# A change to a kernel

A Trainium2 kernel in Tile for eight cores. Each change is traced through the code before it is run; then its result is given, and at the end why.

## The inputs

From the reference program:

~~~python
kernel_name = 'mk_prb_d1_jaxref_r4_ee1492'
~~~

The reference program's inputs, by name, type and shape, before any split over the cores:

~~~text
L0_attn_x: bfloat16 [8, 1024, 256]
L0_attn_W1: bfloat16 [256, 1024]
L0_attn_b1: bfloat16 [1024]
L0_attn_W2: bfloat16 [256, 256]
L0_attn_b2: bfloat16 [256]
L0_attn_gamma: bfloat16 [256]
L0_attn_beta: bfloat16 [256]
L0_ffn_ln1_g: bfloat16 [256]
L0_ffn_ln1_b: bfloat16 [256]
L0_ffn_w1: bfloat16 [1024, 256]
L0_ffn_b1: bfloat16 [1024]
L0_ffn_ln2_g: bfloat16 [1024]
L0_ffn_ln2_b: bfloat16 [1024]
L0_ffn_w2: bfloat16 [256, 1024]
L0_ffn_b2: bfloat16 [256]
~~~

## The kernel

This version passes the check below.

~~~python
import concourse.tile as tile
import concourse.bass as bass
from concourse import mybir
from concourse.masks import make_identity
from concourse.libnrt import PhysicalAddress
from concourse.replica_groups import get_dma_mask_from_physical, logical_to_physical_core_id
F32 = mybir.dt.float32
BF = mybir.dt.bfloat16
I32 = mybir.dt.int32
ALU = mybir.AluOpType
ACTF = mybir.ActivationFunctionType
AX = mybir.AxisListType
EPS = 1e-5
GROUP = [list(range(8))]
def input_shard_spec():
    return {"L0_attn_x": (("core_a", "core_b", "hbm"), None, None)}
def kernel(tc, ins, outs):
    with tc.manual_schedule(engines={mybir.EngineType.PE, mybir.EngineType.Activation, mybir.EngineType.DVE,
                                    mybir.EngineType.Pool, mybir.EngineType.SP}):
        _kernel(tc, ins, outs)
def _kernel(tc, ins, outs):
    nc = tc.nc
    P = 128
    x_d = ins["L0_attn_x"]
    out_v = outs[0].rearrange("r (p j) d -> p r (j d)", p=P)
    with (
        tc.tile_pool(name="cst", bufs=1) as cst,
        tc.tile_pool(name="wrk", bufs=4) as wrk,
        tc.tile_pool(name="big", bufs=1) as big,
        tc.tile_pool(name="att", bufs=4) as attp,
        tc.tile_pool(name="evr", bufs=2) as evp,
        tc.tile_pool(name="psu", bufs=2, space=bass.MemoryType.PSUM) as psu,
        tc.tile_pool(name="psa", bufs=1, space=bass.MemoryType.PSUM) as psa,
        tc.tile_pool(name="psm", bufs=1, space=bass.MemoryType.PSUM) as psm,
    ):
        def misc(shape, dt=F32):
            return psm.tile(shape, dt, name="misc")
        x_sb = cst.tile([P, 8, 256], BF, name="x_sb")
        xv = x_d[0].rearrange("(p j) d -> p j d", p=P)
        W1_sb = cst.tile([P, 2, 1024], BF, name="W1_sb")
        W1v = ins["L0_attn_W1"].rearrange("(c p) e -> p c e", p=P)
        vo = {}
        off = 0
        for nm in ("L0_attn_gamma", "L0_attn_beta", "L0_ffn_ln1_g",
                   "L0_ffn_ln1_b", "L0_ffn_ln2_g", "L0_ffn_ln2_b", "L0_ffn_b1"):
            vo[nm] = off
            off += ins[nm].shape[0] // P
        vecs = cst.tile([off, P], BF, name="vecs")
        def vload(eng, nm):
            n = ins[nm].shape[0] // P
            eng.dma_start(out=vecs[vo[nm]:vo[nm] + n, :], in_=ins[nm].rearrange("(a b) -> a b", b=P))
        nc.sync.dma_start(out=x_sb[:, 0:2, :], in_=xv[:, 0:2, :])
        nc.scalar.dma_start(out=x_sb[:, 2:4, :], in_=xv[:, 2:4, :])
        nc.sync.dma_start(out=W1_sb[:, :, 512:1024], in_=W1v[:, :, 512:1024])
        b1r = cst.tile([8, P], BF, name="b1r")
        nc.scalar.dma_start(out=b1r[:], in_=ins["L0_attn_b1"].rearrange("(a b) -> a b", b=P))
        bv_pad = cst.tile([P, 256], BF, name="bv_pad")
        nc.vector.memset(bv_pad[:], 0.0)
        ones_bf = cst.tile([P, 512], BF, name="ones_bf")
        nc.vector.memset(ones_bf[:], 1.0)
        nc.sync.dma_start(out=W1_sb[:, :, 256:512], in_=W1v[:, :, 256:512])
        nc.sync.dma_start(out=bv_pad[0:1, :], in_=ins["L0_attn_b1"].rearrange("(a b) -> a b", a=1)[:, 256:512])
        nc.sync.dma_start(out=x_sb[:, 4:8, :], in_=xv[:, 4:8, :])
        for nm in vo:
            vload(nc.sync, nm)
        for c in range(2):
            nc.sync.dma_start(out=W1_sb[:, c, 0:256], in_=W1v[:, c, 0:256])
        w1_sb = cst.tile([P, 8, 256], BF, name="w1_sb")
        w1v = ins["L0_ffn_w1"].rearrange("(c p) d -> p c d", p=P)
        for c in range(0, 8, 2):
            nc.sync.dma_start(out=w1_sb[:, c:c + 2, :], in_=w1v[:, c:c + 2, :])
        w2_sb = cst.tile([P, 2, 1024], BF, name="w2_sb")
        w2v = ins["L0_ffn_w2"].rearrange("(c p) h -> p c h", p=P)
        for c in range(2):
            nc.sync.dma_start(out=w2_sb[:, c, :], in_=w2v[:, c, :])
        W2_sb = cst.tile([P, 2, 256], BF, name="W2_sb")
        W2v = ins["L0_attn_W2"].rearrange("(c p) d -> p c d", p=P)
        for c in range(2):
            nc.sync.dma_start(out=W2_sb[:, c, :], in_=W2v[:, c, :])
        b2_bc = cst.tile([P, 2, 256], BF, name="b2_bc")
        for i, nm in enumerate(("L0_attn_b2", "L0_ffn_b2")):
            nc.sync.dma_start(out=b2_bc[:, i, :], in_=ins[nm].rearrange("(a b) -> a b", a=1).to_broadcast([P, 256]))
        dum = cst.tile([P, 1], F32, name="dum")
        epst = cst.tile([P, 1], F32, name="epst")
        nc.vector.memset(epst[:], EPS)
        epsy = cst.tile([P, 1], F32, name="epsy")
        nc.vector.memset(epsy[:], EPS * 2.0 ** 20)
        nc.scalar.preload_act_table(ACTF.Sqrt)
        pidx = cst.tile([P, 1], I32, name="pidx")
        nc.gpsimd.iota(pidx[:], pattern=[[0, 1]], base=0, channel_multiplier=1)
        mhalf = cst.tile([P, 8], F32, name="mhalf")
        nc.gpsimd.memset(mhalf[:], -0.5)
        ident = cst.tile([P, P], BF, name="ident")
        make_identity(nc, ident[:])
        vpad = cst.tile([P, 8, 2304], BF, name="vpad")
        masks = cst.tile([P, 2], F32, name="masks")
        pbit = cst.tile([P, 1], I32, name="pbit")
        warm = misc([P, 512])
        def warm_up(n):
            for _ in range(n):
                nc.tensor.matmul(warm[:], lhsT=ones_bf[:, 0:P], rhs=ones_bf[:], start=True, stop=True)
        warm_up(7)
        W2c = cst.tile([P, 2, 257], BF, name="W2c")
        W2f = cst.tile([P, 8, 257], BF, name="W2f")
        c256 = cst.tile([P, P], BF, name="c256")
        c1024 = cst.tile([P, P], BF, name="c1024")
        cmean = cst.tile([P, P], F32, name="cmean")
        def vzero(lo, hi):
            nc.gpsimd.memset(vpad[:, lo:hi, :].rearrange("p a b -> p (a b)").bitcast(F32), 0.0)
        def late_consts():
            nc.vector.tensor_scalar(pbit[:], pidx[:], 27, 31, op0=ALU.logical_shift_left, op1=ALU.logical_shift_right)
            nc.vector.tensor_copy(masks[:, 1:2], pbit[:])
            nc.vector.tensor_scalar(masks[:, 0:1], masks[:, 1:2], -1.0, 1.0, op0=ALU.mult, op1=ALU.add)
        late_consts()
        vzero(0, 2)
        vzero(2, 4)
        def later_consts():
            vzero(4, 6)
            nc.gpsimd.memset(c256[:], 1.0 / 256)
            nc.gpsimd.memset(c1024[:], 1.0 / 1024)
            nc.gpsimd.memset(cmean[:], 1.0 / 262144)
            nc.gpsimd.memset(W2c[:, :, 256:257], 1.0)
            nc.gpsimd.memset(W2f[:, :, 256:257], 1.0)
        mv = cst.tile([P, 8, 2], F32, name="mv")
        r1 = cst.tile([P, 8], F32, name="r1")
        r12 = cst.tile([P, 8], F32, name="r12")
        xn = cst.tile([P, 8, 256], BF, name="xn")
        xnT = cst.tile([P, 4, 2, 256], BF, name="xnT")
        b1T = cst.tile([P, 8], F32, name="b1T")
        vT = cst.tile([P, off], F32, name="vT")
        def vcol(nm, i):
            return vT[:, vo[nm] + i: vo[nm] + i + 1]
        def ln_stat(j):
            st = wrk.tile([P, 6], F32, name="bst")
            nc.vector.bn_stats(st[:], x_sb[:, j, :])
            nc.vector.bn_aggr(mv[:, j, :], st[:])
        def ln_r(j0, nj):
            ve = wrk.tile([P, 4], F32, name="ve")
            nc.gpsimd.tensor_scalar(ve[:, 0:nj], mv[:, j0:j0 + nj, 1], EPS, None, op0=ALU.add)
            nc.gpsimd.tensor_tensor(r1[:, j0:j0 + nj], ve[:, 0:nj], mhalf[:, 0:nj], op=ALU.pow)
        def ln_x(j):
            nc.vector.tensor_scalar(xn[:, j, :], x_sb[:, j, :], mv[:, j, 0:1], r1[:, j:j + 1],
                                    op0=ALU.subtract, op1=ALU.mult)
        def ln_r_act(j0, nj):
            sd = wrk.tile([P, 2], F32, name="sd")
            nc.scalar.activation(sd[:, 0:nj], mv[:, j0:j0 + nj, 1], ACTF.Sqrt, bias=epst[:], scale=1.0)
            return sd
        def bn(j):
            st = wrk.tile([P, 6], F32, name="bst")
            nc.vector.bn_stats(st[:], x_sb[:, j, :])
            return st
        def agg(j, st):
            nc.vector.bn_aggr(mv[:, j, :], st[:])
        sd = []
        for j in range(2):
            agg(j, bn(j))
            sd.append(ln_r_act(j, 1))
        nc.scalar.activation(dum[:], epst[:], ACTF.Silu, scale=1.0)
        for j in range(2):
            nc.vector.reciprocal(r1[:, j:j + 1], sd[j][:, 0:1])
            ln_x(j)
        def tp_tile(j, tp):
            for c in range(2):
                o = (2 * c + j % 2) * P
                nc.tensor.transpose(tp[:, o:o + P], xn[:, j, c * P:(c + 1) * P], ident[:])
        def tp_pair(jj, tp):
            for j in (2 * jj, 2 * jj + 1):
                tp_tile(j, tp)
        def tp_evac(jj, tp):
            nc.vector.tensor_copy(xnT[:, jj, :, :].rearrange("p c t -> p (c t)"), tp)
        tp0 = psa.tile([P, 1024], BF, name="av")
        tp1 = psu.tile([P, 3, 1024], BF, name="u")
        for j in range(2):
            tpj = tp0[:, 0:256] if j == 0 else tp1[:, 0, 0:256]
            for c in range(2):
                nc.tensor.transpose(tpj[:, c * P:(c + 1) * P], xn[:, j, c * P:(c + 1) * P], ident[:])
            nc.vector.tensor_copy(xnT[:, 0, :, j * P:(j + 1) * P], tpj.rearrange("p (c t) -> p c t", c=2))
            if j == 0:
                tpb = misc([P, 8], BF)
                nc.tensor.transpose(tpb[:], b1r[:], ident[0:8, 0:8])
                nc.vector.tensor_copy(b1T[:], tpb[:])
        st2 = bn(2)
        st3 = bn(3)
        agg(2, st2)
        agg(3, st3)
        ln_r(2, 2)
        later_consts()
        qT = cst.tile([P, 2, 1024], BF, name="qT")
        kT = cst.tile([P, 2, 1024], BF, name="kT")
        km = cst.tile([P, 2, 2, 1024], BF, name="km")
        uT = cst.tile([P, 2, 1024], BF, name="uT")
        PROJ = {"q": (qT, 512), "k": (kT, 768), "u": (uT, 0)}
        def proj_mm(o, nm, c, t0, n):
            base = PROJ[nm][1]
            for kc in range(2):
                rhs = xnT[:, t0 // 256, kc, :] if n == 256 else xnT[:, t0 // 256:t0 // 256 + 2, kc, :]
                nc.tensor.matmul(o[:, 0:n], lhsT=W1_sb[:, kc, base + c * P: base + (c + 1) * P], rhs=rhs,
                                 start=kc == 0, stop=kc == 1)
        def proj_evac(src, nm, c, t0, n):
            dst, base = PROJ[nm]
            nc.scalar.activation(dst[:, c, t0:t0 + n], src, ACTF.Silu, bias=b1T[:, base // P + c:base // P + c + 1], scale=1.0)
            if nm == "k":
                for par in range(2):
                    nc.vector.tensor_scalar(km[:, c, par, t0:t0 + n], kT[:, c, t0:t0 + n],
                                            masks[:, par:par + 1], None, op0=ALU.mult)
        def v_tile(o, j):
            for kc in range(2):
                nc.tensor.matmul(o, lhsT=xnT[:, j // 2, kc, (j % 2) * P:(j % 2 + 1) * P], rhs=W1_sb[:, kc, 256:512],
                                 start=kc == 0, stop=False)
            nc.tensor.matmul(o, lhsT=ones_bf[:, 0:P], rhs=bv_pad[:], start=False, stop=True)
        def v_bank(pt, j0):
            for i in range(2):
                v_tile(pt[:, i * 256:(i + 1) * 256], j0 + i)
        def v_evac(pt, j0):
            src = pt.rearrange("p (b h e) -> p b h e", b=2, e=16)
            dst = vpad[:, j0:j0 + 2, :].rearrange("p j (h f) -> p j h f", f=144)[:, :, :, 0:16]
            nc.scalar.activation(dst, src, ACTF.Silu, scale=1.0)
        def side_unit(nm, c, t0, n):
            st = {}
            def S():
                st["pt"] = misc([P, 512])
                proj_mm(st["pt"], nm, c, t0, n)
            def A():
                proj_evac(st["pt"][:, 0:n], nm, c, t0, n)
            return dict(S=S, A=A, V=None, att=False, side=True, s=110 + n * 1.03, a=145 + n / 1.2)
        def v_unit(j0):
            st = {}
            def S():
                st["pt"] = misc([P, 512])
                v_bank(st["pt"], j0)
            def A():
                v_evac(st["pt"][:], j0)
            return dict(S=S, A=A, V=None, att=False, side=True, s=900, a=480)
        def proj_unit(*items):
            st = {}
            def S():
                pt = st["pt"] = psu.tile([P, 3, 512], F32, name="u")
                for bank, it in enumerate(items):
                    if it[0] == "v":
                        v_bank(pt[:, bank, :], it[1])
                    else:
                        proj_mm(pt[:, bank, :], *it)
            def A():
                pt = st["pt"]
                i = 0
                while i < len(items):
                    it = items[i]
                    if it[0] == "v":
                        v_evac(pt[:, i, :], it[1])
                        i += 1
                    else:
                        nm, c, t0, n = it
                        k = i + 1
                        while k < len(items) and items[k][0:3] == (nm, c, t0 + n):
                            n += items[k][3]
                            k += 1
                        proj_evac(pt[:, i:k, :].rearrange("p a b -> p (a b)")[:, 0:n], nm, c, t0, n)
                        i = k
            runs = []
            for it in items:
                if it[0] != "v" and runs and runs[-1][0] != "v" and it[0:3] == (runs[-1][0], runs[-1][1], runs[-1][2] + runs[-1][3]):
                    runs[-1] = runs[-1][0:3] + (runs[-1][3] + it[3],)
                else:
                    runs.append(it)
            return dict(S=S, A=A, V=None, att=False,
                        s=110 + sum(790 if it[0] == "v" else it[3] * 1.03 for it in items),
                        a=sum(480 if it[0] == "v" else 145 + it[3] / 1.2 for it in runs))
        s12 = cst.tile([P, 4], F32, name="s12")
        wq1 = cst.tile([P, 2, 1024], BF, name="wq1")
        wq2 = cst.tile([P, 8, 256], BF, name="wq2")
        xc = cst.tile([P, 8, 256], F32, name="xc")
        hT = cst.tile([P, 2, 1024], BF, name="hT")
        gT = cst.tile([P, 8, 1024], BF, name="gT")
        F_sb = cst.tile([P, 8, 258], F32, name="F_sb")
        wt1 = cst.tile([P, 8, 256], BF, name="wt1")
        wt2 = cst.tile([P, 2, 1024], BF, name="wt2")
        wg2 = w1_sb
        wga = cst.tile([P, 2, 256], BF, name="wga")
        cv = cst.tile([P, 256], F32, name="cv")
        ghs = cst.tile([P, 4], F32, name="ghs")
        rs = [cst.tile([P, 4], F32, name="rs%d" % i) for i in range(2)]
        thr = cst.tile([P, 4], F32, name="thr")
        def rowsum(w, i, hh):
            nc.vector.tensor_reduce(rs[i][:, hh:hh + 1], w[:, hh * 512:(hh + 1) * 512], axis=AX.X, op=ALU.add,
                                    apply_absolute_value=True)
        def mean_scale(i):
            pm = misc([P, 4])
            nc.tensor.matmul(pm[:], lhsT=cmean[:], rhs=rs[i][:], start=True, stop=True)
            nc.vector.tensor_reduce(s12[:, i:i + 1], pm[:], axis=AX.X, op=ALU.add)
            nc.vector.tensor_scalar(s12[:, i:i + 1], s12[:, i:i + 1], EPS, None, op0=ALU.max)
            nc.vector.tensor_scalar(thr[:, 2 * i:2 * i + 1], s12[:, i:i + 1], 0.5, None, op0=ALU.mult)
            nc.vector.tensor_scalar(thr[:, 2 * i + 1:2 * i + 2], s12[:, i:i + 1], -0.5, None, op0=ALU.mult)
        def ternary(dst, w, i, hh):
            sl = slice(hh * 512, (hh + 1) * 512)
            neg = wrk.tile([P, 512], BF, name="neg")
            nc.vector.tensor_scalar(neg[:], w[:, sl], thr[:, 2 * i + 1:2 * i + 2], None, op0=ALU.is_lt)
            nc.vector.scalar_tensor_tensor(dst[:, sl], w[:, sl], thr[:, 2 * i:2 * i + 1], neg[:],
                                           op0=ALU.is_gt, op1=ALU.subtract)
        def xn2_tile(j):
            t = wrk.tile([P, 256], BF, name="xn2")
            nc.vector.tensor_scalar(t[:], x_sb[:, j, :], mv[:, j, 0:1], r12[:, j:j + 1],
                                    op0=ALU.subtract, op1=ALU.mult)
            return t
        queue, queue2 = [], []
        into = [queue]
        w1f = w1_sb[:].rearrange("p c d -> p (c d)")
        w2f = w2_sb[:].rearrange("p c h -> p (c h)")
        wt1f = wt1[:].rearrange("p c d -> p (c d)")
        wt2f = wt2[:].rearrange("p c h -> p (c h)")
        xn2 = {}
        bb = big.tile([P, 10, P], BF, name="bb")
        def add(pe, dve, fn, *args):
            into[0].append((pe * 0.515 + 130 if pe else 0, dve, fn, args))
        def gap():
            add(0, -1, None)
        late = {"pe": 0.0, "dve": 0.0}
        def step_bg(room, span, before, few=False):
            pe = dve = cnt = 0
            chain = True
            late["blocked"] = False
            skip = False
            while queue or queue2:
                q = queue2 if skip or not queue or (queue2 and queue2[0][2] is late.get("sums")) else queue
                if not q:
                    break
                p, d, fn, args = q[0]
                if few and dve + d > 450:
                    break
                if d < 0:
                    if cnt == 0:
                        q.pop(0)
                        if q is queue:
                            skip = True
                            continue
                    break
                if p and (not chain or p > room or late["dve"] > before + 200):
                    late["blocked"] = chain and p > room
                    break
                if cnt and (late["dve"] + dve + d > span + 350):
                    break
                if not cnt and not p and late["dve"] > span:
                    break
                q.pop(0)
                fn(*args)
                room -= p + (d + 250 if p and d else 0)
                chain = chain and p > 0
                pe += p
                dve += d
                cnt += 1
            late["dve"] = max(0.0, late["dve"] + dve - span)
            return pe
        def xnT_half1():
            tp = misc([P, 1024], BF)
            for jj in (2, 3):
                tp_pair(jj, tp[:, (jj - 2) * 512:(jj - 1) * 512])
            for jj in (2, 3):
                tp_evac(jj, tp[:, (jj - 2) * 512:(jj - 1) * 512])
        def vecs_T():
            tpv = misc([P, off], BF)
            nc.tensor.transpose(tpv[:], vecs[:], ident[0:off, 0:off])
            nc.vector.tensor_copy(vT[:], tpv[:])
            for c in range(2):
                nc.gpsimd.tensor_scalar(bb[:, c, :], ones_bf[:, 0:P], vcol("L0_attn_beta", c), None, op0=ALU.mult)
            for hc in range(8):
                nc.gpsimd.tensor_scalar(bb[:, 2 + hc, :], ones_bf[:, 0:P], vcol("L0_ffn_ln2_b", hc), None, op0=ALU.mult)
        def second_norm():
            vv = wrk.tile([P, 8], F32, name="vv")
            nc.gpsimd.tensor_mul(vv[:], r1[:], r1[:])
            nc.gpsimd.tensor_mul(vv[:], vv[:], mv[:, :, 1])
            nc.gpsimd.tensor_scalar(vv[:], vv[:], EPS, None, op0=ALU.add)
            nc.gpsimd.tensor_tensor(vv[:], vv[:], mhalf[:], op=ALU.pow)
            nc.gpsimd.tensor_mul(r12[:], r1[:], vv[:])
        def scale1():
            mean_scale(0)
            for k in range(2):
                nm = ("L0_ffn_ln1_g", "L0_ffn_ln1_b")[k]
                nc.vector.tensor_scalar(ghs[:, 2 * k:2 * k + 2], vT[:, vo[nm]:vo[nm] + 2], s12[:, 0:1], None, op0=ALU.mult)
        def hT_norm(j):
            xn2[j] = xn2_tile(j)
        def hT_make(gidx, c):
            tp = misc([P, 512], BF)
            for jj in range(4):
                nc.tensor.transpose(tp[:, jj * P:(jj + 1) * P], xn2[4 * gidx + jj][:, c * P:(c + 1) * P], ident[:])
            nc.vector.tensor_scalar(hT[:, c, gidx * 512:(gidx + 1) * 512], tp[:],
                                    ghs[:, c:c + 1], ghs[:, 2 + c:3 + c], op0=ALU.mult, op1=ALU.add)
        def wq1_make(c, hh):
            tp = misc([P, 512], BF)
            for i in range(4):
                nc.tensor.transpose(tp[:, i * P:(i + 1) * P], wt1[:, 4 * hh + i, c * P:(c + 1) * P], ident[:])
            nc.vector.tensor_copy(wq1[:, c, hh * 512:(hh + 1) * 512], tp[:])
        def wq2_make(hq):
            tp = misc([P, 2, 256], BF)
            for i in range(2):
                for c in range(2):
                    nc.tensor.transpose(tp[:, i, c * P:(c + 1) * P], wt2[:, c, (2 * hq + i) * P:(2 * hq + i + 1) * P], ident[:])
            nc.vector.tensor_copy(wq2[:, 2 * hq:2 * hq + 2, :], tp[:])
        def wg2_make(h0):
            for hc in range(h0, h0 + 4):
                nc.vector.tensor_scalar(wg2[:, hc, :], wq2[:, hc, :], vcol("L0_ffn_ln2_g", hc), None, op0=ALU.mult)
        def wga_make():
            for c in range(2):
                nc.vector.tensor_scalar(wga[:, c, :], W2_sb[:, c, :], vcol("L0_attn_gamma", c), None, op0=ALU.mult)
            nc.vector.tensor_add(cv[:], b2_bc[:, 0, :], b2_bc[:, 1, :])
        def W2c_make():
            cm = misc([P, 256])
            for c in range(2):
                nc.tensor.matmul(cm[:], lhsT=c256[:], rhs=wga[:, c, :], start=c == 0, stop=c == 1)
            cms = big.tile([P, 256], F32, name="cms")
            nc.vector.tensor_copy(cms[:], cm[:])
            for c in range(2):
                nc.gpsimd.tensor_sub(W2c[:, c, 0:256], wga[:, c, :], cms[:])
        def W2f_make():
            cm = misc([P, 256])
            for hc in range(8):
                nc.tensor.matmul(cm[:], lhsT=c1024[:], rhs=wg2[:, hc, :], start=hc == 0, stop=hc == 7)
            xn2["cms"] = big.tile([P, 256], F32, name="cms2")
            nc.vector.tensor_copy(xn2["cms"][:], cm[:])
        def W2f_sub(h0):
            nc.vector.tensor_sub(W2f[:, h0:h0 + 4, 0:256], wg2[:, h0:h0 + 4, :],
                                 xn2["cms"][:].rearrange("p (a d) -> p a d", a=1).to_broadcast([P, 4, 256]))
        def cv_a():
            pa = misc([P, 256])
            for c in range(2):
                nc.tensor.matmul(pa[:], lhsT=bb[:, c, :], rhs=W2_sb[:, c, :], start=c == 0, stop=c == 1)
            nc.vector.tensor_add(cv[:], cv[:], pa[:])
        def cv_b():
            pa = misc([P, 256])
            for hc in range(8):
                nc.tensor.matmul(pa[:], lhsT=bb[:, 2 + hc, :], rhs=wq2[:, hc, :], start=hc == 0, stop=hc == 7)
            nc.vector.scalar_tensor_tensor(cv[:], pa[:], s12[:, 1:2], cv[:], op0=ALU.mult, op1=ALU.add)
            for j in range(8):
                nc.gpsimd.tensor_add(xc[:, j, :], x_sb[:, j, :], cv[:])
        def stat2(j):
            ln_stat(j)
            ln_stat(j + 1)
            ln_r(j, 2)
        def xnT_q1():
            tp = psa.tile([P, 1024], BF, name="av")
            tp_pair(1, tp)
            tp_evac(1, tp[:, 0:512])
        add(0, 900, stat2, 4)
        add(0, 900, stat2, 6)
        add(0, 0, vzero, 6, 8)
        gap()
        for j in range(4, 8):
            add(0, 256, ln_x, j)
        add(300, 662, xnT_half1)
        add(0, 1, second_norm)
        for hh in range(4):
            add(0, 602, rowsum, w1f, 0, hh)
        for hh in range(4):
            add(0, 602, rowsum, w2f, 1, hh)
        add(40, 106, vecs_T)
        for j in range(4):
            add(0, 256, hT_norm, j)
        add(0, 700, wga_make)
        add(8, 800, scale1)
        add(8, 600, mean_scale, 1)
        def tern1(hh):
            add(0, 1000, ternary, wt1f, w1f, 0, hh)
        def tern2(hh):
            add(0, 1000, ternary, wt2f, w2f, 1, hh)
        tern1(0)
        add(512, 452, hT_make, 0, 0)
        tern1(1)
        add(512, 452, hT_make, 0, 1)
        for j in range(4, 8):
            add(0, 256, hT_norm, j)
        add(512, 331, wq1_make, 0, 0)
        tern1(2)
        add(512, 331, wq1_make, 1, 0)
        tern1(3)
        add(512, 452, hT_make, 1, 0)
        tern2(0)
        add(512, 331, wq1_make, 0, 1)
        tern2(1)
        add(512, 331, wq1_make, 1, 1)
        tern2(2)
        add(512, 452, hT_make, 1, 1)
        tern2(3)
        for hq in range(4):
            add(512, 331, wq2_make, hq)
        add(512, 333, W2c_make)
        add(0, 800, wg2_make, 0)
        add(0, 800, wg2_make, 4)
        add(1950, 333, W2f_make)
        add(0, 1135, W2f_sub, 0)
        add(0, 1135, W2f_sub, 4)
        add(512, 335, cv_a)
        def rsqrt_from(dst, S, Q, n, eps, cnt, lo=0, hi=128):
            m2 = wrk.tile([P, cnt], F32, name="m2%d" % cnt)
            nc.vector.scalar_tensor_tensor(m2[lo:hi], S, 1.0 / (n * n), S, op0=ALU.mult, op1=ALU.mult)
            var = wrk.tile([P, cnt], F32, name="var%d" % cnt)
            nc.vector.scalar_tensor_tensor(var[lo:hi], Q, 1.0 / n, m2[lo:hi], op0=ALU.mult, op1=ALU.subtract)
            nc.gpsimd.tensor_scalar(var[lo:hi], var[lo:hi], 0.0, eps, op0=ALU.max, op1=ALU.add)
            nc.gpsimd.tensor_tensor(dst, var[lo:hi], mhalf[lo:hi, 0:cnt], op=ALU.pow)
        rF = cst.tile([P, 8], F32, name="rF")
        def bg_ffn():
            pf = {}
            def part(j, hh):
                if hh == 0:
                    pf[j] = misc([P, 258])
                    gj = gT[:, :, j * P:(j + 1) * P]
                    pf[j, 1] = attp.tile([P, 8, P], BF, name="gsq", bufs=2)
                    nc.vector.tensor_mul(pf[j, 1][:], gj, gj)
                for hc in range(4 * hh, 4 * hh + 4):
                    nc.tensor.matmul(pf[j][:, 0:257], lhsT=gT[:, hc, j * P:(j + 1) * P], rhs=W2f[:, hc, :],
                                     start=hc == 0, stop=hc == 7)
            def sums(j):
                part(j, 1)
                for hc in range(8):
                    nc.tensor.matmul(pf[j][:, 257:258], lhsT=pf[j, 1][:, hc, :], rhs=ones_bf[:, 0:1],
                                     start=hc == 0, stop=hc == 7)
                nc.vector.tensor_copy(F_sb[:, j, :], pf[j][:])
            def factor(j0):
                sl = slice(j0, j0 + 4)
                rr = wrk.tile([P, 4], F32, name="rr")
                rsqrt_from(rr[:], F_sb[:, sl, 256], F_sb[:, sl, 257], 1024, EPS, 4)
                nc.gpsimd.tensor_mul(rF[:, sl], rr[:], s12[:, 1:2].to_broadcast([P, 4]))
            def fold(j):
                nc.vector.scalar_tensor_tensor(xc[:, j, :], F_sb[:, j, 0:256], rF[:, j:j + 1], xc[:, j, :],
                                               op0=ALU.mult, op1=ALU.add)
            late["sums"] = sums
            for h in range(2):
                into[0] = (queue, queue2)[h]
                for j in range(4 * h, 4 * h + 4):
                    add(1028, 600, part, j, 0)
                    add(1400, 333, sums, j)
                    if j == 0:
                        add(2048, 396, cv_b)
                add(0, 500, factor, 4 * h)
                gap()
                for j in range(4 * h, 4 * h + 4):
                    add(0, 396, fold, j)
            into[0] = queue
        zT = cst.tile([P, 2, 1024], BF, name="zT")
        zsq = cst.tile([P, 2, 1024], BF, name="zsq")
        Y_sb = F_sb
        rY = cst.tile([P, 8], F32, name="rY")
        yo = xn
        def y_matmul(py, q0, m, part=None):
            lo = q0 % P
            hi = lo + m
            for c in range(2):
                if part is None or part == c:
                    nc.tensor.matmul(py[lo:hi, 0:257], lhsT=zT[:, c, q0:q0 + m], rhs=W2c[:, c, :], start=c == 0, stop=c == 1)
        def q_matmul(out, q0, m):
            lo = q0 % P
            hi = lo + m
            for c in range(2):
                nc.tensor.matmul(out[lo:hi], lhsT=zsq[:, c, q0:q0 + m], rhs=ones_bf[:, 0:1],
                                 start=c == 0, stop=c == 1)
        def bg_out(q0, n):
            m = min(n, P)
            lo = q0 % P
            hi = lo + m
            j0, nj = q0 // P, (n + P - 1) // P
            def ymul(j):
                py = misc([P, 258])
                y_matmul(py, j * P + lo, m)
                q_matmul(py[:, 257:258], j * P + lo, m)
                nc.vector.tensor_copy(Y_sb[lo:hi, j, :], py[lo:hi, :])
            def factor():
                sl = slice(j0, j0 + nj)
                rsqrt_from(rY[lo:hi, sl], Y_sb[lo:hi, sl, 256], Y_sb[lo:hi, sl, 257], 256, EPS * 2.0 ** 20, nj, lo=lo, hi=hi)
            def fin(j):
                nc.vector.scalar_tensor_tensor(yo[lo:hi, j, :], Y_sb[lo:hi, j, 0:256], rY[lo:hi, j:j + 1], xc[lo:hi, j, :],
                                               op0=ALU.mult, op1=ALU.add)
            into[0] = queue if j0 < 4 else queue2
            for j in range(j0, j0 + nj):
                add(800, 333, ymul, j)
            add(0, 500, factor)
            gap()
            for j in range(j0, j0 + nj):
                add(0, 396, fin, j)
                if nj == 1 or (j - j0) % 2 == 1:
                    add(0, 0, gather, j - min(1, nj - 1), min(2, nj), lo, hi)
            into[0] = queue
        tail = {}
        def tail_pre(q0, m):
            py = tail["py"] = misc([P, 258])
            y_matmul(py, q0, m, 0)
        def tail_out(q0, m):
            j, lo, hi = q0 // P, q0 % P, q0 % P + m
            py = tail["py"]
            y_matmul(py, q0, m, 1)
            m2 = wrk.tile([P, 1], F32, name="m2t")
            nc.scalar.activation(m2[lo:hi], py[lo:hi, 256:257], ACTF.Square, scale=1.0 / 16)
            pq = psu.tile([P, 3, 512], F32, name="u")
            q_matmul(pq[:, 0, 0:1], q0, m)
            var = wrk.tile([P, 1], F32, name="vart")
            nc.vector.tensor_scalar(var[lo:hi], pq[lo:hi, 0, 0:1], m2[lo:hi], 0.0, op0=ALU.subtract, op1=ALU.max)
            sd = wrk.tile([P, 1], F32, name="sdt")
            nc.scalar.activation(sd[lo:hi], var[lo:hi], ACTF.Sqrt, bias=epsy[lo:hi], scale=1.0 / 256)
            nc.vector.reciprocal(rY[lo:hi, j:j + 1], sd[lo:hi])
            nc.vector.scalar_tensor_tensor(yo[lo:hi, j, :], py[lo:hi, 0:256], rY[lo:hi, j:j + 1], xc[lo:hi, j, :],
                                           op0=ALU.mult, op1=ALU.add)
            gather_to_0(j, 1, lo, hi)
        wq1f = wq1[:].rearrange("p c d -> p (c d)")
        hTf = hT[:].rearrange("p c d -> p (c d)")
        wq2f = wq2[:].rearrange("p c d -> p (c d)")
        def gather(j0, nj, lo, hi):
            k = tail["g"] = tail.get("g", -1) + 1
            if k in (0, 1):
                ev = evp.tile([P, 8, nj * 256], BF, name="ev")[:]
            else:
                ev = {2: gT[:].rearrange("p a b -> p (a b)"), 3: wq1f, 4: hTf, 5: wq2f}[k][:, 0:nj * 2048].rearrange("p (r f) -> p r f", r=8)
            src = yo[lo:hi, j0:j0 + nj, :].rearrange("p j d -> p (j d)")
            with tc.collective(replica_groups=GROUP, shared_outs=[ev[lo:hi]], sems=1) as cc:
                (recv,) = cc.sems
                cc.remote_dma_broadcast_einops(ev[lo:hi], src, remote_sem=recv, repeat="R p f -> S p R f")
                cc.wait_inc(recv, 16, acquire=[ev[lo:hi]])
            nc.sync.dma_start(out=out_v[lo:hi, :, j0 * 256:(j0 + nj) * 256], in_=ev[lo:hi])
        def gather_to_0(j0, nj, lo, hi):
            ev = wq2f[:, 0:nj * 2048].rearrange("p (r f) -> p r f", r=8)
            src = yo[lo:hi, j0:j0 + nj, :].rearrange("p j d -> p (j d)")
            with tc.collective(replica_groups=GROUP, shared_outs=[ev[lo:hi]], sems=1) as cc:
                (recv,) = cc.sems
                for arm in tc.SwitchCoreId([mybir.EngineType.Pool], n=128):
                    rank = arm.logical % 8
                    phys = [logical_to_physical_core_id(arm.logical - rank + r) for r in range(8)]
                    masks = [get_dma_mask_from_physical(p, phys[0]) for p in phys]
                    to = PhysicalAddress.from_phys(phys[0])
                    cc.remote_dma(ev[lo:hi, rank, :], src, remote_sem=recv, pid=to.pnc, routing_id=to.rid,
                                  dma_engine_mask=masks[rank])
                    if rank == 0:
                        cc.wait_inc(recv, sum(m.bit_count() for m in masks), acquire=[ev[lo:hi]])
            nc.sync.dma_start(out=out_v[lo:hi, :, j0 * 256:(j0 + nj) * 256], in_=ev[lo:hi])
        def att_unit(blocks):
            st = {}
            def S():
                ut = st["ut"] = psu.tile([P, 3, 512], F32, name="u")
                for ki in range(max(512 // b["n"] for b in blocks)):
                    for i, b in enumerate(blocks):
                        n = b["n"]
                        if ki >= 512 // n:
                            continue
                        c, g, par = b["c"], b["g"], b["par"]
                        kt = b["kt0"] + ki
                        nc.tensor.matmul(ut[:, i, ki * n:(ki + 1) * n],
                                         lhsT=km[32 * g:32 * g + 32, c, par, kt * P:(kt + 1) * P],
                                         rhs=qT[32 * g:32 * g + 32, c, b["q0"]:b["q0"] + n],
                                         start=True, stop=True)
            def A():
                nb = len(blocks)
                at = st["at"] = attp.tile([P, 3, 512], BF, name="at")
                nc.scalar.activation(at[:, 0:nb, :].rearrange("p a b -> p (a b)"),
                                     st["ut"][:, 0:nb, :].rearrange("p a b -> p (a b)"), ACTF.Silu, scale=1.0)
            def V(part, tiled):
                at = st["at"]
                s0 = blocks[0]["sec"]
                mine = [(i, b) for i, b in enumerate(blocks) if (b["sec"] is s0) == (part == 0)]
                if not mine:
                    return
                sec = mine[0][1]["sec"]
                if sec["av"] is None:
                    sec["av"] = psa.tile([P, 512], F32, name="av")
                    tiled = False
                n = sec["n"]
                nk = 512 // n
                order = [(ki, i, b) for ki in range(nk) for i, b in mine]
                for ki, i, b in order:
                    hh = 2 * b["g"] + b["par"]
                    base = b["c"] * 1152 + hh * P
                    lo, hi = (32 * b["g"], 32 * b["g"] + 32) if tiled and sec["left"] > 1 else (0, P)
                    nc.tensor.matmul(sec["av"][lo:hi, 0:n], lhsT=vpad[:, b["kt0"] + ki, base + lo:base + hi],
                                     rhs=at[:, i, ki * n:(ki + 1) * n],
                                     start=sec["left"] == 64, stop=sec["left"] == 1)
                    sec["left"] -= 1
                if sec["left"] == 0:
                    sec["done"](sec)
            return dict(S=S, A=A, V=V, att=True, s=375, a=51 + 427 * len(blocks), nb=len(blocks), n=blocks[-1]["n"],
                        closing=lambda: any(b["sec"]["left"] <= 512 // b["n"] * len(blocks) for b in blocks),
                        first=lambda: any(b["sec"]["av"] is None for b in blocks))
        pend = []
        units = []
        def flush():
            if pend:
                units.append(att_unit(list(pend)))
                pend.clear()
        def section(q0, n, c, specials=None, last=False):
            nk = 512 // n
            def done(sec):
                nc.vector.tensor_mul(zT[:, c, q0:q0 + n], sec["av"][:, 0:n], uT[:, c, q0:q0 + n])
                nc.vector.tensor_mul(zsq[:, c, q0:q0 + n], zT[:, c, q0:q0 + n], zT[:, c, q0:q0 + n])
                if c == 1:
                    if last:
                        tail_out(q0, n)
                    else:
                        bg_out(q0, n)
            sec = {"av": None, "left": 64, "done": done, "n": n}
            cnt = 0
            for ktg in range(8 // nk):
                for par in range(2):
                    for g in range(4):
                        if specials and cnt in specials:
                            for sp in specials[cnt]:
                                if sp == "flush":
                                    flush()
                                else:
                                    units.append(sp)
                        pend.append(dict(c=c, g=g, par=par, kt0=ktg * nk, q0=q0, n=n, sec=sec))
                        cnt += 1
                        if len(pend) == 3:
                            flush()
        def gelu_units():
            blks = [(hc, hf) for hc in range(8) for hf in range(2)]
            us = []
            i0 = 0
            for k in range(8):
                pool, nb = (psu, 3) if k % 2 == 0 else (psm, 1)
                bs = blks[i0:i0 + nb]
                i0 += nb
                def mk(bs, pool):
                    st = {}
                    def S():
                        if pool is psu:
                            st["pt"] = psu.tile([P, 3, 512], F32, name="u")
                        else:
                            st["pt"] = pool.tile([P, 1, 512], F32, name="misc" if pool is psm else "av")
                        for i, (hc, hf) in enumerate(bs):
                            for kc in range(2):
                                nc.tensor.matmul(st["pt"][:, i, :], lhsT=wq1[:, kc, hc * P:(hc + 1) * P],
                                                 rhs=hT[:, kc, hf * 512:(hf + 1) * 512], start=kc == 0, stop=kc == 1)
                    def A():
                        i = 0
                        while i < len(bs):
                            hc, hf = bs[i]
                            w = 2 if hf == 0 and i + 1 < len(bs) else 1
                            nc.scalar.activation(gT[:, hc, hf * 512:(hf + w) * 512],
                                                 st["pt"][:, i:i + w, :].rearrange("p a b -> p (a b)"),
                                                 ACTF.Gelu, bias=vcol("L0_ffn_b1", hc), scale=1.0)
                            i += w
                    return dict(S=S, A=A, V=None, att=False, s=110 + 526 * len(bs), a=1569 if len(bs) == 3 else 571, gelu=True, side=pool is not psu)
                us.append(mk(bs, pool))
            return ["flush"] + us
        section(0, 256, 0, {
            6: [side_unit("k", 0, 256, 256)],
            8: ["flush", proj_unit(("u", 0, 0, 512)), v_unit(2)],
            14: [dict(side_unit("k", 0, 512, 512), lead=1)],
            16: ["flush", proj_unit(("q", 0, 256, 512)), v_unit(4)],
            19: [v_unit(6)],
            25: [dict(side_unit("q", 0, 768, 256), lead=1)],
        })
        section(256, 512, 0, {
            10: [proj_unit(("k", 1, 0, 512), ("k", 1, 512, 512))],
            22: [proj_unit(("q", 1, 0, 512), ("q", 1, 512, 512))],
            34: [proj_unit(("u", 1, 0, 512), ("u", 1, 512, 512))],
            46: [proj_unit(("u", 0, 512, 512))],
        })
        section(0, 256, 1, {0: gelu_units()})
        section(256, 256, 1)
        section(512, 256, 1)
        section(768, 128, 0)
        section(768, 128, 1)
        section(896, 64, 0)
        section(896, 64, 1)
        section(960, 64, 0)
        section(960, 64, 1, last=True)
        flush()
        tpk = psu.tile([P, 3, 512], F32, name="u")
        proj_mm(tpk[:, 0, :], "k", 0, 0, 256)
        tpq = psu.tile([P, 3, 512], F32, name="u")
        proj_mm(tpq[:, 0, :], "q", 0, 0, 256)
        proj_evac(tpk[:, 0, 0:256], "k", 0, 0, 256)
        proj_evac(tpq[:, 0, 0:256], "q", 0, 0, 256)
        for j in range(2, 4):
            ln_x(j)
        vm = misc([P, 512])
        va = psa.tile([P, 512], F32, name="av")
        vs01 = [va[:, 0:256], vm[:, 0:256]]
        for j in range(2):
            v_tile(vs01[j], j)
        for j in range(2):
            nc.scalar.activation(vpad[:, j, :].rearrange("p (h f) -> p h f", f=144)[:, :, 0:16],
                                 vs01[j].rearrange("p (h e) -> p h e", e=16), ACTF.Silu, scale=1.0)
        units[0]["S"]()
        units[1]["S"]()
        xnT_q1()
        n = len(units)
        emit, cur, done_psu, idx = [], 2, 0, []
        cnt = 0
        for u in units:
            idx.append(cnt)
            cnt += 0 if u.get("side") else 1
        for i in range(n):
            e = []
            while cur < n and cur <= i + units[cur].get("lead", 2 if units[cur].get("side") and not units[cur].get("gelu") else 3) and (units[cur].get("side") or idx[cur] <= done_psu + 1):
                e.append(cur)
                cur += 1
            if not units[i].get("side"):
                done_psu += 1
            emit.append(e)
        first_gelu = min(i for i in range(n) if units[i].get("gelu"))
        units[first_gelu]["a"] += 1283
        units[first_gelu + 8]["a"] += 1283
        vq = []
        order = {}
        acount = 0
        es = [sum(units[k]["s"] for k in e) for e in emit] + [0]
        for i in range(n):
            u = units[i]
            u["A"]()
            for k in emit[i]:
                units[k]["S"]()
            nxt = units[i + 1] if i + 1 < n else None
            before = late["pe"] + es[i]
            room = u["a"] - before
            if nxt:
                room += max(0.0, nxt["a"] - es[i + 1] - 250)
            acount += u["att"]
            order[i] = acount
            for k, part in ((i - 2, 1), (i - 1, 0)):
                if k >= 0 and units[k]["V"]:
                    vq.append((k, part))
            gelu = first_gelu - 1 <= i < first_gelu + 6
            def cost(items, c3, c1):
                return sum((c1 if units[k]["n"] >= 256 else c1 + 30) * units[k]["nb"] if c3 is None or units[k]["first"]() else c3
                           for k, part in items if part == 0)
            vs = list(vq)
            vt = cost(vs, 372, 280)
            must = i >= n - 5 or any(acount >= order[k] + 3 for k, part in vs)
            if first_gelu <= i < first_gelu + 6 or (i < first_gelu and not must and before + vt > u["a"] + 300):
                vs, vt = [], 0
            vf = cost(vs, None, 280)
            if i == first_gelu + 6:
                bg_ffn()
                for k, part in vs:
                    units[k]["V"](part, True)
                before += vt
                vs, vt, vf = [], 0, 0
                vq.clear()
            side = any(units[k].get("side") for e in emit[:i + 1] for k in e if k > i)
            closing = any(units[k]["closing"]() for k, part in vs)
            pe = step_bg(-1 if gelu or side else room - vt, u["a"], before, closing)
            if closing:
                late["dve"] += 300
            full = i < n - 3 and pe < 250 and nxt and not gelu and before + pe + vf <= u["a"] + 60 and not late["blocked"]
            if i == n - 1:
                tail_pre(960, 64)
            if vs:
                vq.clear()
            for k, part in vs:
                units[k]["V"](part, not full)
            late["pe"] = max(0.0, before + pe + (vf if full else vt) - u["a"])
        nc.scalar.preload_act_table(ACTF.Sqrt)
        while queue or queue2:
            step_bg(1e9, 1e9, 1e9)
        units[-2]["V"](1, True)
        units[-1]["V"](0, False)
        units[-1]["V"](1, False)
~~~

## The check

Each version is built for the chip and then run in the instruction-level simulator with its race detector on. The run must end, and the outputs must be finite and agree with the reference within bounds. A version can fail by a data race, a semaphore race, a deadlock, NaN or inf, wrong values, a read of memory that it has not written, or a refusal by the build. The simulator fills memory that was never written with NaN and refuses most reads of bytes that still belong to an earlier tile. Tile gives a tile its slot at its first write; tiles of one tag take their slots in the order in which the code first writes them, while other ready work may be reordered; a deadlock over slots is found when the kernel is built.

## Change 1, to the kernel above

~~~diff
--- before.py
+++ after.py
@@ -736,7 +736,8 @@
             return ["flush"] + us
         section(0, 256, 0, {
             6: [side_unit("k", 0, 256, 256)],
-            8: ["flush", proj_unit(("u", 0, 0, 512)), v_unit(2)],
+            8: ["flush", proj_unit(("u", 0, 0, 512))],
+            11: [v_unit(2)],
             14: [dict(side_unit("k", 0, 512, 512), lead=1)],
             16: ["flush", proj_unit(("q", 0, 256, 512)), v_unit(4)],
             19: [v_unit(6)],
~~~

### Trace

1. Hunk (only one): `v_unit(2)` leaves the list at count 8 and gets its own key, `11: [v_unit(2)]`. It touches the `misc` PSUM tag (psm, bufs=1), `vpad[:, 2:4]`, the unit indices, and through `emit`, `es` and `step_bg` the place where queued work is issued.

2. Unit list. Section one has n=256, nk=2 and eight blocks per `ktg`. Old: 4 proj u, 5 v_unit(2), 6 att(8-10), 7 att(11-13), 8 side k(512,512). New: 4 proj u, 5 att(8-10), 6 v_unit(2), 7 att(11-13), 8 side k, 9 att(14,15). From unit 7 on the indices agree.

3. Does att(8-10), which reads `vpad` rows 2 and 3, run V before the evacuation? V is queued by `((i - 2, 1), (i - 1, 0))`, so V of unit 5 comes at i=6 at the earliest, after `u["A"]()` of unit 6. The lag closes this. Its S needs `km` at tokens 256-511, which A of unit 2 writes at i=2, while S of unit 5 is emitted at i=4.

4. Emission, from `idx[cur] <= done_psu + 1` and lead 2 for sides: i=0 [2], i=1 [3], i=2 [4], i=3 [], i=4 [5, 6], i=5 [7], i=6 [], i=7 [8, 9]. Every S precedes its A. `misc` holds unit 6's tile from i=4 to i=6 and unit 8's from i=7, so side tiles do not overlap and no slot cycle appears.

5. Unit 8's S is `proj_mm(..., "k", 0, 512, 512)`, reading `xnT[:, 2:4, kc, :]`. The only writer of those columns is `xnT_half1`, a queued item behind `stat2` twice, `vzero`, a gap and four `ln_x`. Is it popped by i=6? Its p is 300*0.515+130 = 284.5. While a side tile is pending, `step_bg(-1 if gelu or side ...)` forbids PE items.

6. New version, i=0: side, first `stat2` popped; the second would give 1800 > 1682. i=1: side, second `stat2` and `vzero`, then the gap stops it. i=2: before=637, vs dropped since 637+372 > 658; the gap is popped, skip is set, queue2 is empty, loop ends. late pe = 637-358 = 279.

7. i=3: emit is empty, so side is False; vt=372, room=626. The four `ln_x` are popped (1024 of 1255). The first has p=0, so chain turns False and `if p and (not chain ...` stops `xnT_half1`. late pe = 0.

8. i=4: es = 375+900 = 1275, unit 6 pending, room -1: blocked. late pe = 1275-572 = 703. V is dropped (1647 > 872). i=5: before=1078, side still True: blocked. V of unit 3 runs, vt=372; late pe = 1450-1332 = 118.

9. i=6: side is False at last. before=118, a=480; es[7] = 637+375 = 1012, so room = 362 + (1332-1012-250) = about 431. vs = [(5, 0)], vt=372, and 118+372 does not exceed 780, so V is kept. `room - vt` is about 59, below 284.5: `xnT_half1` breaks out with blocked=True.

10. i=7 emits `units[8]["S"]()` before its own `step_bg`. At that place in the program nothing has written `xnT[:, 2:4]`: the two early pairs fill only jj=0 and, by `xnT_q1`, jj=1. A dependency can only follow a writer traced earlier, so the later write becomes a write after the read.

11. Old order as a test of the model: v_unit(2) is emitted at i=3, giving side at i=3 and 4. At i=5, before = 77+375 = 452, V is dropped (452+744 > 780), and room = 28+1082 = 1110. `xnT_half1` fits at 284.5 and is popped two iterations before unit 8's S. The arithmetic agrees with the passing code.

12. Consequence: the eight-bank rules and semaphores are untouched, but matmuls of unit 8 take a moving operand from SBUF columns never written. These are NaN-filled bytes, which would go through `kT` and `km` into the attention if the run continued.

13. Weighing: the V ordering and `misc` slots hold. The host-side schedule is deterministic, so the unwritten read of `xnT` is certain on every schedule. The forecast is a read of memory not yet written, with NaN as its downstream form.

Verdict before the run: it reads memory that it has not written, or goes out of bounds (chance of passing: 5 in 100).

### Result

The version read memory that it had not written, or went out of bounds.

~~~text
concourse.bass_interp.WorkerFailure: Worker process crashed during simulation: 1 (exit code 1), 2 (exit code 1), 3 (exit code 1), 4 (exit code 1), 5 (exit code 1), 6 (exit code 1), 7 (exit code 1), 8 (exit code 1)
Worker 1 raised RuntimeError: Attempt to read data for sbuf tensor xnT_198 (id: 34) accessed memory that's uninitialized
(The other workers' errors are in this exception's `raised`, and on stderr.)
~~~

## Trying a fix

Steps 9 and 10 found it: the unwritten tensor `xnT` in the message is the moving operand of unit 8, issued before `xnT_half1`. One repair is to free room before that read. Placing the side unit after the count-16 flush does so and keeps `11: [v_unit(2)]`.

~~~diff
--- before.py
+++ after.py
@@ -739,6 +739,5 @@
             8: ["flush", proj_unit(("u", 0, 0, 512))],
             11: [v_unit(2)],
-            14: [dict(side_unit("k", 0, 512, 512), lead=1)],
-            16: ["flush", proj_unit(("q", 0, 256, 512)), v_unit(4)],
+            16: ["flush", dict(side_unit("k", 0, 512, 512), lead=1), proj_unit(("q", 0, 256, 512)), v_unit(4)],
             19: [v_unit(6)],
             25: [dict(side_unit("q", 0, 768, 256), lead=1)],
~~~

Unit 8 becomes att(14,15), unit 9 the side unit. At i=6, before is 493, V is dropped because 865 exceeds 780, and room is about 1069, so `xnT_half1` is popped. Unit 9's S comes at i=8 and its A at i=9, just before S of att(16-18) reads `km`. The `misc` tiles stay apart. The remaining risk is that shifted queue pops reach the Gelu units too late; from index 10 the unit order is unchanged, so it weighs little. Chance of passing: 85 in 100.

The patched version passed the check.

The run confirms that `xnT_half1` now precedes the side unit's read; it confirms no modelled room figure, and the patched version was not run on a chip. The patch cures the fault and keeps key 11, but it adds no line that ties `xnT_half1` to its readers; the order still rests on the modelled room. It gives up slack: A of the side unit and S of att(16-18), which reads its `km`, now share i=9. Calling the item explicitly before S of unit 8 is another place, untested.

## Why change 1 failed

A read can depend only on a writer traced before it. Where the queued writer is traced depends on `step_bg`, which is called with -1 while an emitted side unit is pending and otherwise takes a PE item only if its cost fits the room and no item without PE work was popped before it in that call. No line ties `xnT_half1` to its readers.

Before the change, `v_unit(2)` as unit 5 put the bars on i=3 and i=4, and the room of 1110 at i=5 let the item out in time. With key 11 the bars fall on i=4 and i=5, about 59 of room is left at i=6 against a cost of 284.5, and S of unit 8 follows at i=7. The protection rested on cost estimates and on where the bars fell.

A chip would be harmed too (not run): by the code, the c=0 half of the keys for tokens 512 to 1023 would come from leftover SBUF bytes. So would the c=0 half of the queries for tokens 512 to 767: the bar still holds at i=7, and S of unit 10, which reads `xnT[:, 1:3]`, is emitted at i=8 before that iteration's `step_bg`.

The trace in hindsight. Right, by the right cause. Steps 9 and 10 decided it, and their figures hold. Recounted: unit indices, emissions, 279 after i=2, 703 after i=4, 118 after i=5, and step 11's 77, 452 and 1110 for the passing order all agree with the code. The wording of step 4 slips: "lead 2 for sides" is the default and leaves out unit 8's own `lead=1`, which the step's list, with unit 8 at i=7, does use.

The first message names only the tensor `xnT`; that the read is unit 8's, and of columns 2 and 3 of its second axis, follows from the code. The patched version keeps `v_unit(2)` at count 11 and passes, so that position does no harm once the item precedes the side unit. Step 12's NaN path stays not run, since the simulator stopped at the read. The trace did not name a further early reader, unit 10; the same patch puts it after the item, and the passing run shows no other fault behind the first.

To carry over. When a unit is moved in a list whose background work is released by cost estimates and by "side pending" bars, replay the iterations up to each reader of a buffer that a queued item writes. Confirm that the item is popped before that reader is emitted.
